# A change to a kernel

A Trainium2 kernel in raw Bass. Each change is traced through the code before it is run; then its result is given, and at the end why.

## The inputs

From the reference program:

~~~python
kernel_name = 'mk_xattn_ffn_d2_seqx_r8_52f7ee'
~~~

The reference program's inputs, by name, type and shape:

~~~text
x: float32 [8, 256, 128]
ctx_1024: float32 [8, 256, 128]
mask_Bx1xSxS2_ik1: int32 [8, 1, 256, 256]
L0_xattn_Wq: float32 [128, 128]
L0_xattn_bq: float32 [128]
L0_xattn_Wk: float32 [128, 128]
L0_xattn_bk: float32 [128]
L0_xattn_Wv: float32 [128, 128]
L0_xattn_bv: float32 [128]
L0_xattn_Wo: float32 [128, 128]
L0_xattn_bo: float32 [128]
L0_ffn_w1: float32 [512, 128]
L0_ffn_conv_w: float32 [512, 1, 3]
L0_ffn_conv_b: float32 [512]
L0_ffn_w2: float32 [128, 512]
L1_xattn_Wq: float32 [128, 128]
L1_xattn_bq: float32 [128]
L1_xattn_Wk: float32 [128, 128]
L1_xattn_bk: float32 [128]
L1_xattn_Wv: float32 [128, 128]
L1_xattn_bv: float32 [128]
L1_xattn_Wo: float32 [128, 128]
L1_xattn_bo: float32 [128]
L1_ffn_router_w: float32 [8, 128]
L1_ffn_fc1_w: float32 [8, 512, 128]
L1_ffn_fc2_w: float32 [8, 128, 512]
~~~

## The kernel

This version passes the check below. Parts that the changes do not touch are left out, as marked.

~~~python
import numpy as np
import concourse.bass as bass
from concourse import mybir
from contextlib import ExitStack
F32 = mybir.dt.float32
F32R = mybir.dt.float32r
BF16 = mybir.dt.bfloat16
I32 = mybir.dt.int32
U32 = mybir.dt.uint32
ALU = mybir.AluOpType
ACT = mybir.ActivationFunctionType
AX = mybir.AxisListType
# ... lines 13 to 50 left out
def build(nc, inp, out):
    NB, S, D = inp["x"].shape
    NT = S // P
# ... lines 54 to 59 left out
    E, EH, _ = inp["L1_ffn_fc1_w"].shape
# ... lines 61 to 76 left out
    with ExitStack() as ctx:
# ... lines 78 to 81 left out
        ps = ctx.enter_context(nc.psum_tensor("ps", [P, 8, 512], F32))
# ... lines 83 to 104 left out
        xnT_all = sb("xnT_all", [P, NB, S])
# ... lines 106 to 108 left out
        wq, wk, wv, wo, bq, bk, bv, bo = ([None, None] for _ in range(8))
        for l in range(2):
            wq[l], wk[l], wv[l], wo[l] = (sb(f"w{n}{l}", [P, D]) for n in "qkvo")
            bq[l], bk[l] = (sb(f"b{n}{l}", [P, 1]) for n in "qk")
            bv[l], bo[l] = sb(f"bv{l}", [P, 1]), sb(f"bo{l}", [P, D])
# ... lines 114 to 144 left out
        xn = sb("xn", [P, NT, D])
# ... lines 146 to 219 left out
        class Ln:
            def __init__(self, n):
                self.st = sem(n + "_ln_stats")
                self.rstd = sem(n + "_ln_rstd")
                self.xn = sem(n + "_ln_xn")
# ... lines 225 to 227 left out
                if n != "a1":
                    self.xs = sem(n + "_ln_xT_sb")
# ... lines 230 to 242 left out
                self.pv = s("pv")
                self.o_sb = s("o_sb")
                self.oT_ps, self.rden, self.o_norm = s("oT_ps"), s("rden"), s("o_norm")
                self.nT_ps, self.nT_sb = s("nT_ps"), s("nT_sb")
                self.y_ps, self.x_new = s("y_ps"), s("x_new")
                if n == "a0":
                    return
                self.k_in, self.k_q = s("mask_in"), s("mask_q")
                self.kT_ps, self.kT_sb = s("maskT_ps"), s("maskT_sb")
                self.r_x, self.r_ps, self.r_log = s("router_x"), s("router_ps"), s("router_logits")
                self.r_top = s("router_top")
                self.r_member = s("router_member")
                self.r_gap, self.r_half, self.r_w = s("router_gap"), s("router_tanh"), s("router_weight")
                self.rank_ps, self.rank_sb = s("rank_ps"), s("rank_sb")
                self.slot = s("slot")
                self.rows = s("rows")
                self.scattered = s("scattered")
        ln_pre, ln_a0, ln_f0, ln_a1 = Ln("pre"), Ln("a0"), Ln("f0"), Ln("a1")
        att = [Att("a0"), Att("a1")]
        fa_kept = sem("fa_kept")
        h_ps, h_act = sem("h_ps"), sem("h_act")
        g_ps, g_stat, g_round, g_int = sem("g_ps"), sem("g_stat"), sem("g_round"), sem("g_int")
        gi_ps, gi_sb, fy_ps, fx_new = sem("gi_ps"), sem("gi_sb"), sem("fy_ps"), sem("fx_new")
        t_op, t_ready = sem("t_op"), sem("t_ready")
        landed = [sem(f"landed{s}") for s in range(PACKS)]
        y_out = [sem(f"y_out{s}") for s in range(PACKS)]
        m_xT_ps, m_xT_sb = sem("m_xT_ps"), sem("m_xT_sb")
        m_weights, m_up, m_act = sem("m_weights"), sem("m_up"), sem("m_act")
        m_y_ps, m_y_sb = sem("m_y_ps"), sem("m_y_sb")
        y_added = sem("y_added")
        block = ctx.enter_context(nc.Block())
        def exists(b):
            return not isinstance(b, int) or 0 <= b < NB
        def after(b, k):
            return not isinstance(b, int) or b > k
        def bodies(eng, body, part, between={}):
            l = 0 if part in ("main 0", "tail") else 1
            if part == "head":
                body(-2, 0)
                return
            if part == "tail":
                body(NB + 1, 1)
                return
            if l == 1:
                for b in range(-1, NB):
                    body(b, b % 2)
                return
            for b in range(-2, 2):
                body(b, b % 2)
                if b in between:
                    between[b]()
            with eng.Fori(1, NB // 2 - 1) as t:
                body(t * 2, 0)
                body(t * 2 + 1, 1)
            for b in range(NB - 2, NB + 1):
                body(b, b % 2)
# ... lines 299 to 312 stand in the diff
        def hidden_ps(r, c):
            return ps[:, 2 * r + c // 2, c % 2 * S:c % 2 * S + S]
        def one(t, b):
            return t[:, bass.ds(b, 1)].rearrange("p o f -> p (o f)")
        def x_tiles(b):
            return x_res[:, bass.ds(b * NT, NT), :]
        def x_tile(b, i):
            return x_res[:, bass.ds(b * NT + i, 1), :].rearrange("p o d -> p (o d)")
        def hold(eng, semaphore, value):
            eng.wait_ge(semaphore, value)
            eng.sem_inc(held, 1)
        def minus_ones(eng, r):
            for j in range(HPS):
                last = eng.memset(k_blocks[r][j * HR:j * HR + 2, :, j, :].bitcast(F32), -1.0)
            last.then_inc(stack_zeroed, 1)
        def ln_stats(eng, s, b, produced):
            hold(eng, *produced)
            for i in range(NT):
# ... lines 331 to 336 stand in the diff
        def ln_power(eng, s, b):
            hold(eng, s.st, b * 2 + 2)
            eng.tensor_scalar(ln_ve[:, 0:NT], ln_mv[:, 0:NT, 1], LN_EPS, None, ALU.add).then_inc(s.rstd, 1)
            eng.wait_ge(s.rstd, b * 2 + 1)
            eng.tensor_tensor(ln_rstd[:, 0:NT], ln_ve[:, 0:NT], minus_half[:, 0:NT], ALU.pow).then_inc(s.rstd, 1)
        def ln_apply(eng, s, b, add_bias=None):
            eng.wait_ge(s.rstd, b * 2 + 2)
            eng.wait_ge(s.xT, b)
            for i in range(NT):
                last = eng.tensor_scalar(xn[:, i, :], x_tile(b, i), ln_mv[:, i, 0:1], ln_rstd[:, i:i + 1],
                                         ALU.subtract, ALU.mult)
            last.then_inc(s.xn, 1)
            if add_bias is not None:
                eng.wait_ge(s.xn, b + 1)
                eng.tensor_tensor(x_tiles(b), x_tiles(b),
                                  add_bias[:, None, :].to_broadcast([P, NT, D]), ALU.add).then_inc(s.q, 1)
        def quant_factors(eng, s, b):
            eng.wait_ge(s.xn, b + 1)
            eng.tensor_reduce(qa[:, :, 0], xn[:, :, :], AX.X, ALU.max, apply_absolute_value=True).then_inc(s.q, 1)
            eng.wait_ge(s.q, b * 6 + 1)
            eng.tensor_scalar(qa[:, :, 1], qa[:, :, 0], QUANT_EPS, 1.0 / 127.0, ALU.max, ALU.mult).then_inc(s.q, 1)
            eng.wait_ge(s.q, b * 6 + 2)
            eng.reciprocal(qa[:, :, 2], qa[:, :, 1]).then_inc(s.q, 1)
        def quantise_rows(eng, s, b):
            hold(eng, s.q, b * 6 + 3)
            for i in range(NT):
                last = eng.tensor_scalar(xn[:, i, :], xn[:, i, :], qa[:, i, 2:3], ROUND, ALU.mult, ALU.add)
            last.then_inc(s.q, 1)
            hold(eng, s.q, b * 6 + 4)
            eng.tensor_scalar(xn[:, :, :], xn[:, :, :], ROUND + 127.0, ROUND - 128.0, ALU.min, ALU.max).then_inc(s.q, 1)
            hold(eng, s.q, b * 6 + 5)
            for i in range(NT):
                last = eng.tensor_scalar(xn[:, i, :], xn[:, i, :], ROUND, qa[:, i, 1:2], ALU.subtract, ALU.mult)
            last.then_inc(s.q, 1)
        def xn_transposes(eng, s, b, bank, col, ready):
            eng.wait_ge(*ready)
            for i in range(NT):
                last = eng.transpose(ps[:, bank, col + i * P:col + (i + 1) * P], xn[:, i, :], ident[:, :])
            last.then_inc(s.xT, 1)
        def stack_loads(eng, a, b, r, half):
            sets = slice(2 * half, 2 * half + 2)
            q_src = q_dram[r].rearrange("(s j) w q -> (j w) s q", j=HPS)
            eng.dma_start(q_stack[r][:, sets, :].bitcast(F32), q_src[:, sets, :]).then_inc(a.stack[half], DMA)
            for j in range(HPS):
                k_src = k_dram[r].rearrange("(s j) w q -> j w s q", j=HPS)[j]
                eng.dma_start(k_blocks[r][j * HR + DH:(j + 1) * HR, sets, j, :].bitcast(F32),
                              k_src[:, sets, :]).then_inc(a.stack[half], DMA)
        def max_loads(eng, a, b, r, half):
            eng.wait_ge(a.mT_sb, b * 2 + half + 1)
            for part in range(2):
                eng.dma_start(q_stack[r][part:part + (HPS - 1) * HR + 1:HR, 2 * half:2 * half + 2, :].bitcast(F32),
                              maxT[part * HPS:(part + 1) * HPS, half, :, :]).then_inc(a.m_in[half], DMA)
        def context_load(eng, a, b):
            eng.dma_start(ctx_in[:, :, :], inp["ctx_1024"][bass.ds(b, 1)].rearrange("o (i p) d -> p (o i) d", p=P)
                          ).then_inc(a.ctx_in, DMA)
        def mask_load(eng, a, b):
# ... lines 393 to 410 left out
        def attention_sync(eng, l, part, between={}):
# ... lines 412 to 455 left out
        def _(eng):
# ... lines 457 to 465 left out
            for l in range(2):
# ... lines 467 to 469 left out
                eng.dma_start(bo[l][:, :], inp[f"L{l}_xattn_bo"].partition_broadcast(P)).then_inc(bias_loaded, DMA)
# ... lines 471 to 532 left out
        def row_copies(eng, t, r):
# ... lines 534 to 538 left out
            eng.wait_ge(ln_a1.xn, t + 1)
# ... lines 540 to 595 left out
        def attention_gpsimd(eng, l, part, between={}):
# ... lines 597 to 626 left out
                src = row_max[:, :, half * 8:half * 8 + 8].rearrange("p i (s j) -> p i s j", j=HPS)
                hi, lo = (max_split[:, :, half, :, part, :] for part in range(2))
                eng.tensor_scalar(hi, src, 1.0, 1.0, ALU.mult, ALU.mult).then_inc(a.m_hi, 1)
                eng.wait_ge(a.m_hi, b * 2 + half + 1)
                eng.tensor_tensor(lo, src, hi.bitcast(F32), ALU.subtract).then_inc(a.m_split, 1)
            bodies(eng, body, part, between)
        @block.gpsimd
        def _(eng):
            eng.memset(ident[:, :], 0.0).then_inc(const_ready, 1)
            eng.memset(zeros[:, :], 0.0).then_inc(const_ready, 1)
            eng.wait_ge(const_ready, 1)
            eng.affine_select(out=ident[:, :], in_=ident[:, :], compare_op=ALU.not_equal, fill=1.0, base=0,
                              pattern=[[-1, P]], channel_multiplier=1).then_inc(const_ready, 1)
            eng.memset(minus_half[:, :], -0.5).then_inc(const_ready, 1)
            eng.memset(k_blocks[1][:, :, :, :].bitcast(F32), 0.0).then_inc(cast_ready, 1)
            eng.memset(mean_ones[:, :], 1.0 / (FF * D)).then_inc(const_ready, 1)
            for e in range(E):
                last = eng.memset(iota_e[:, e:e + 1], float(e))
            last.then_inc(const_ready, 1)
            for r in range(2):
                eng.memset(v_aug[r][:, :, :, :], 1.0).then_inc(const_ready, 1)
            eng.wait_ge(const_ready, 8)
            for half in range(2):
                t = slice(half * NB * NT // 2, (half + 1) * NB * NT // 2)
                eng.wait_ge(ln_pre.st, half * 2 + 2)
                eng.tensor_scalar(ln_ve[:, t], ln_mv[:, t, 1], LN_EPS, None, ALU.add).then_inc(ln_pre.rstd, 1)
                eng.wait_ge(ln_pre.rstd, half * 2 + 1)
                eng.tensor_tensor(ln_rstd[:, t], ln_ve[:, t], minus_half[:, t], ALU.pow).then_inc(ln_pre.rstd, 1)
            def add_output_bias():
                eng.wait_ge(ln_pre.xn, 2)
                eng.wait_ge(bo_new, 2)
                eng.tensor_tensor(x_res[:, :, :], x_res[:, :, :],
                                  bo[0][:, None, :].to_broadcast([P, NB * NT, D]), ALU.add).then_inc(x_biased, 1)
            def routing_constants():
                eng.memset(x_ring[:, :, :], 1.0).then_inc(consts, 1)
                eng.memset(ones[:, :], 1.0)
                eng.memset(t_upto[:, :, :], 1.0)
                eng.memset(tri[:, :], 1.0).then_inc(consts, 1)
                eng.iota(ids[:, :, :], pattern=[[NTOK, 2], [1, NTT]], base=0, channel_multiplier=NTT)
                eng.iota(t_num[:, :], pattern=[[1, NR]], base=0, channel_multiplier=0).then_inc(consts, 1)
                eng.memset(r_before[1][:, :, :], 0.0)
                eng.tensor_scalar(e_base[:, :], iota_e[:, :], float(NTOK), None, ALU.mult).then_inc(consts, 1)
                eng.wait_ge(consts, 2)
                eng.affine_select(out=tri[:, :], in_=tri[:, :], compare_op=ALU.is_gt, fill=0.0, base=0,
                                  pattern=[[1, P]], channel_multiplier=-1).then_inc(consts, 1)
                eng.wait_ge(consts, 5)
                eng.tensor_copy(t_iota[:, :], t_num[:, :]).then_inc(consts, 1)
                eng.wait_ge(consts, 6)
                for w in range(2):
                    eng.tensor_scalar(t_limit[:, w, :], t_iota[:, 0:NTT], float(P), w * (P - 1.0), ALU.mult, ALU.add)
                eng.affine_select(out=t_upto[:, :, :], in_=t_upto[:, :, :], compare_op=ALU.is_ge, fill=0.0, base=0,
                                  pattern=[[1, E], [-1, E]], channel_multiplier=0).then_inc(consts, 1)
            def constants_and_bias():
                add_output_bias()
                routing_constants()
# ... lines 682 to 689 stand in the diff
            if after(b, 0):
                eng.wait_ge(g_ps, b * NT)
            for c in range(FC):
                eng.wait_ge(h_ps, b * 2 + c // 2 + 1)
                last = eng.activation(f_act[:, c, :], hidden_ps(r, c), ACT.Silu, bias=conv_b[:, c:c + 1])
            last.then_inc(h_act, 1)
        def expert_copies(eng, e):
            for w in range(2):
                eng.wait_ge(fc_ps, 2 * e + w + 1)
                at = e * EW + w * EC * P
                eng.activation(experts[:, at:at + EC * P], ps[:, BANKS_E[e % 2][w], :], ACT.Copy).then_inc(fc_done, 1)
            if e + 4 < E:
                expert_load(eng, e + 4)
        def ffn_weight_copies(eng, k):
            eng.wait_ge(wT_ps, k + 2)
            bank = (BANK_X + BANK_O)[k]
            if k < 3:
                dst = w1T[:, k, :, :].rearrange("p c h -> p (c h)")
            else:
                dst = w2T[:, :, :].rearrange("p c h -> p (c h)") if k == 3 else routerT[:, :]
            eng.activation(dst, ps[:, bank, 0:dst.shape[-1]], ACT.Copy).then_inc(wT_sb, 1)
        def logits_copy(eng, t, r):
            a = att[1]
            eng.wait_ge(a.r_ps, t + 1)
            if after(t, 1):
                eng.wait_ge(a.r_top, 3 * (t - 1))
            eng.activation(r_log[r][:, :, :].rearrange("p i e -> p (i e)"), ps[:, BANK_M, 0:NT * E],
                           ACT.Copy).then_inc(a.r_log, 1)
        def gap_tanh(eng, t):
            a = att[1]
            eng.wait_ge(a.r_gap, t + 1)
            eng.activation(r_gap[:, :], r_gap[:, :], ACT.Tanh, scale=0.5).then_inc(a.r_half, 1)
        def router_input(eng, t):
            a = att[1]
            eng.wait_ge(ln_a1.xT, t + 1)
            if after(t, 0):
                eng.wait_ge(a.r_ps, t)
            eng.activation(r_x[:, :], ps[:, BANK_M, 0:S], ACT.Copy).then_inc(a.r_x, 1)
        def rank_copy(eng, t):
            a = att[1]
            eng.wait_ge(a.rank_ps, t + 1)
            if after(t, 0):
                eng.wait_ge(a.slot, t * 7)
            if t == EARLY_B:
                eng.wait_ge(t_ready, 1)
            eng.activation(r_rank[:, :, :].rearrange("p n e -> p (n e)"), ps[:, BANK_M, S:S + (NT + 1) * E],
                           ACT.Copy).then_inc(a.rank_sb, 1)
        def attention_scalar(eng, l, part, between={}):
            a, at = att[l], AT[l]
            s = (ln_a0, ln_a1)[l]
            def body(b, r):
                for n in range(H):
                    if exists(b):
                        eng.wait_ge(a.t_ps, b * 16 + n + 1)
                        if n % HPS == 0 and (n >= 8 or after(b, 0)):
# ... lines 745 to 747 left out
                    if l == 0 and n == at["a_x"] and exists(b - 2):
                        eng.wait_ge(s.xT, b - 1)
                        eng.activation(one(xnT_all, b - 2), ps[:, BANK_M, 0:S], ACT.Copy).then_inc(s.xs, 1)
                    if l == 1 and n == at["a_log"] and exists(b - 2):
                        logits_copy(eng, b - 2, r)
                    if n == at["a_ctx"] and exists(b + 2):
                        eng.wait_ge(a.cT_ps, b + 3)
                        eng.activation(ctxT[r][:, :], ps[:, misc_bank(l, b), 0:S], ACT.Copy).then_inc(a.cT_sb, 1)
# ... lines 756 to 759 left out
                    if n == at["a_norm"] and exists(b - 1):
                        eng.wait_ge(a.nT_ps, b)
                        eng.activation(o_normT[:, :], ps[:, BANK_O[1], 0:S], ACT.Copy).then_inc(a.nT_sb, 1)
                    if n == at["a_v"] and exists(b + 1):
# ... lines 764 to 768 left out
                        eng.activation(v_aug[1 - r][:, :, :, 0:DH],
                                       ps[:, BANK_M, 0:NT * D].rearrange("p (i h d) -> p i h d", i=NT, d=DH),
                                       ACT.Copy).then_inc(a.v_sb, 1)
# ... lines 772 to 795 left out
                    if l == 1 and n == at["a_mask"] and exists(b + 1):
                        eng.wait_ge(a.kT_ps, b + 2)
                        eng.activation(mask_k[1 - r][:, :, :].rearrange("p k q -> p (k q)"), ps[:, BANK_M, :],
                                       ACT.Copy, scale=-1.0 / MASK_A).then_inc(a.kT_sb, 1)
# ... lines 800 to 803 left out
            def max_copy(b, half):
# ... lines 805 to 810 left out
                eng.activation(maxT[:, half, :, :].rearrange("p s q -> p (s q)"), ps[0:2 * HPS, bank, :],
                               ACT.Copy).then_inc(a.mT_sb, 1)
            def out_copy(b, half):
# ... lines 814 to 816 left out
                eng.activation(o_raw[:, 2 * half:2 * half + 2, :].rearrange("p s q -> p (s q)"),
                               ps[:, BANK_O[half], :], ACT.Copy).then_inc(a.o_sb, 1)
            bodies(eng, body, part, between)
        def moe_scalar(eng):
            a = att[1]
            def token_copy(j):
                eng.wait_ge(m_xT_ps, j + 1)
                if j >= 2:
                    eng.wait_ge(m_up, j - 1)
                eng.activation(m_xT[:, j % 2, :], ps[:, BANK_XT, 0:P], ACT.Copy).then_inc(m_xT_sb, 1)
            def silu(j):
                eng.wait_ge(m_up, j + 1)
                if j >= 2:
                    eng.wait_ge(m_y_ps, j - 1)
                eng.activation(m_h[:, j % 2, :, :].rearrange("p c t -> p (c t)"), ps[:, BANK_W[j % 2], :],
                               ACT.Silu).then_inc(m_act, 1)
            def y_copy(j):
                eng.wait_ge(m_y_ps, j + 1)
                eng.wait_ge(m_xT_ps, j + 1)
                eng.activation(x_ring[:, j % RING, 0:D], ps[:, BANK_Y[j % 2], 0:D], ACT.Copy,
                               scale=x_ring[:, j % RING, D + 1:D + 2]).then_inc(m_y_sb, 1)
            def step(j):
                if j + 2 < TILES:
                    token_copy(j + 2)
                if j + 1 < TILES:
                    silu(j + 1)
                y_copy(j)
            token_copy(0)
            eng.wait_ge(a.pv, NB * 4)
            eng.wait_ge(a.oT_ps, (NB - 1) * 2)
            eng.activation(o_raw[:, 2:4, :].rearrange("p s q -> p (s q)"), ps[:, BANK_O[1], :], ACT.Copy).then_inc(a.o_sb, 1)
            logits_copy(eng, NB - 2, 0)
            token_copy(1)
            silu(0)
            step(0)
            eng.wait_ge(a.nT_ps, NB)
            eng.activation(o_normT[:, :], ps[:, BANK_O[1], 0:S], ACT.Copy).then_inc(a.nT_sb, 1)
            gap_tanh(eng, NB - 2)
            step(1)
            rank_copy(eng, NB - 2)
            step(2)
            step(3)
            router_input(eng, NB - 1)
            step(4)
            logits_copy(eng, NB - 1, 1)
            step(5)
            step(6)
            gap_tanh(eng, NB - 1)
            rank_copy(eng, NB - 1)
            for j in range(7, TILES):
                step(j)
        def ffn_scalar(eng):
            def rounding(b):
                eng.wait_ge(g_stat, b * 5 + 5)
                eng.wait_ge(g_int, b * 2 * NT)
                for i in range(NT):
                    eng.activation(f_round[:, i, :], ps[:, 4 + i, :], ACT.Copy, scale=fa[:, 1, i:i + 1],
                                   bias=ROUND).then_inc(g_round, 1)
            def int_copy(b):
                for i in range(NT):
                    eng.wait_ge(gi_ps, b * NT + NT)
                    eng.wait_ge(fy_ps, b)
                    eng.activation(f_intT[:, i, :, :].rearrange("p c t -> p (c t)"),
# ... lines 880 to 895 stand in the diff
        @block.scalar
        def _(eng):
            eng.wait_ge(wT_ps, 1)
            eng.activation(wq[0][:, :], ps[:, BANK_M, 0:D], ACT.Copy, scale=QSCALE)
            for n, w in enumerate((wk, wv, wo)):
                last = eng.activation(w[0][:, :], ps[:, BANK_M, (n + 1) * D:(n + 2) * D], ACT.Copy)
            last.then_inc(wT_sb, 1)
            eng.wait_ge(bias_loaded, 8 * DMA)
            for l in range(2):
                eng.activation(bq[l][:, :], bq[l][:, :], ACT.Copy, scale=QSCALE).then_inc(bias_ready, 1)
            eng.wait_ge(const_ready, 2)
            for l in range(2):
                eng.activation(bv_wide[:, l, :], zeros[:, 0:P], ACT.Identity, bias=bv[l][:, 0:1]).then_inc(bias_ready, 1)
            def pre_copies(half):
                for g in range(half * NB // 4, (half + 1) * NB // 4):
                    eng.wait_ge(ln_pre.xT, g + 1)
                    eng.activation(xnT_all[:, 2 * g:2 * g + 2, :].rearrange("p b t -> p (b t)"), ps[:, g, :],
                                   ACT.Copy).then_inc(ln_pre.xs, 1)
            def second_half():
                pre_copies(1)
                eng.wait_ge(w1_loaded, 4 * DMA)
                eng.activation(wq[1][:, :], w_raw[:, 4, :], ACT.Copy, scale=QSCALE).then_inc(wT_sb, 1)
            pre_copies(0)
            attention_scalar(eng, 0, "main 0", {-2: second_half})
            ffn_scalar(eng)
            attention_scalar(eng, 1, "main 1")
            moe_scalar(eng)
        def head_norm(eng, l, t):
            a = att[l]
            o_view = [ps[:, BANK_O[1 - i], :].rearrange("p (h r) -> p h r", r=HR) for i in range(NT)]
            for i in range(NT):
                eng.wait_ge(a.oT_ps, t * 2 + i + 1)
                eng.reciprocal(rden[:, i, :], o_view[i][:, :, DH]).then_inc(a.rden, 1)
            eng.wait_ge(a.nT_ps, t)
            for i in range(NT):
                eng.wait_ge(a.rden, t * 2 + i + 1)
                eng.tensor_tensor(o_norm[:, i, :].rearrange("p (h d) -> p h d", d=DH), o_view[i][:, :, 0:DH],
                                  rden[:, i, :, None].to_broadcast([P, H, DH]), ALU.mult).then_inc(a.o_norm, 1)
        def residual_stats(eng, l, t):
            a = att[l]
            eng.wait_ge(a.y_ps, t + 1)
            if l == 0:
                eng.wait_ge(x_biased, 1)
            else:
                eng.wait_ge(ln_f0.q, t + 1)
            eng.tensor_tensor(x_tiles(t), ps[:, BANK_O[1], S:2 * S].rearrange("p (i d) -> p i d", i=NT),
                              x_tiles(t), ALU.add).then_inc(a.x_new, 1)
            ln_stats(eng, (ln_a0, ln_a1)[l], t, (a.x_new, t + 1))
        def attention_vector(eng, l, part, between={}):
            a, at = att[l], AT[l]
            s = (ln_a0, ln_a1)[l]
            def body(b, r):
                for n in range(H):
                    if exists(b + 1):
                        if l == 0:
# ... lines 951 to 980 left out
                    if n == at["d_ln"] and exists(b - 1):
                        if l == 0:
                            ln_apply(eng, s, b - 1)
# ... lines 984 to 988 left out
        def ln_rows(eng, t, r):
# ... lines 990 to 995 left out
            last.then_inc(ln_a1.xn, 1)
# ... lines 997 to 1089 left out
            weight_copy(8)
            weight_copy(9)
            tile_table(eng, 1)
            eng.wait_ge(t_ready, 2)
            weight_at += list(table_values(eng, 1, 0))
            for j in range(10, TILES):
                weight_copy(j)
            for g in range(NG):
                eng.wait_ge(landed[g], (in_packs(g) + 1) * DMA)
                part = x_res[:, g * GT:(g + 1) * GT, :].rearrange("p n d -> p (n d)")
                eng.tensor_tensor(part, part, y_back[:, g, 0, :], ALU.add).then_inc(y_added, 1)
                eng.wait_ge(y_added, 2 * g + 1)
                eng.tensor_tensor(part, part, y_back[:, g, 1, :], ALU.add).then_inc(y_added, 1)
        def ffn_vector(eng):
            def keep_factors(b):
                if after(b, 0):
                    eng.wait_ge(fx_new, b)
                eng.wait_ge(g_stat, b * 5 + 5)
                eng.tensor_copy(fa_last[:, :], fa[:, 2, :]).then_inc(fa_kept, 1)
            def quant_scale(b):
                for i in range(NT):
                    eng.wait_ge(g_ps, b * NT + i + 1)
                    last = eng.tensor_reduce(fa[:, 0, i:i + 1], ps[:, 4 + i, :], AX.X, ALU.max, apply_absolute_value=True)
                    last.then_inc(g_stat, 1)
                eng.wait_ge(g_stat, b * 5 + 2)
                if after(b, 0):
                    eng.wait_ge(g_round, b * NT)
                eng.tensor_scalar(fa[:, 3, :], fa[:, 0, :], QUANT_EPS, 1.0 / 127.0, ALU.max, ALU.mult).then_inc(g_stat, 1)
                eng.wait_ge(g_stat, b * 5 + 3)
                if after(b, 0):
                    eng.wait_ge(fa_kept, b)
                eng.reciprocal(fa[:, 1, :], fa[:, 3, :]).then_inc(g_stat, 1)
                eng.tensor_scalar(fa[:, 2, :], fa[:, 3, :], wq_stat[:, 3:4], None, ALU.mult).then_inc(g_stat, 1)
            def quant_clip(b):
                for i in range(NT):
                    eng.wait_ge(g_round, b * NT + i + 1)
                    eng.wait_ge(gi_ps, b * NT)
                    eng.tensor_scalar(f_round[:, i, :], f_round[:, i, :], ROUND, 127.0, ALU.subtract,
                                      ALU.min).then_inc(g_int, 1)
                for i in range(NT):
                    eng.wait_ge(g_int, b * 2 * NT + i + 1)
                    eng.tensor_scalar(f_int[:, i, :], f_round[:, i, :], -128.0, None, ALU.max).then_inc(g_int, 1)
            def residual(b):
                eng.wait_ge(fy_ps, b + 1)
                eng.wait_ge(fa_kept, b + 1)
                for i in range(NT):
                    last = eng.scalar_tensor_tensor(out=x_tile(b, i), in0=ps[:, 7, i * P:(i + 1) * P],
                                                    scalar=fa_last[:, i:i + 1], in1=x_tile(b, i), op0=ALU.mult, op1=ALU.add)
                last.then_inc(fx_new, 1)
                ln_stats(eng, ln_f0, b, (fx_new, b + 1))
            def step(b, r):
                if exists(b - 1):
                    keep_factors(b - 1)
                if exists(b):
                    quant_scale(b)
                if exists(b):
# ... lines 1146 to 1153 stand in the diff
        def _(eng):
            eng.memset(k_blocks[0][:, :, :, :].bitcast(F32), 0.0).then_inc(cast_ready, 1)
            def pre_stats(half):
                tiles = range(half * NB * NT // 2, (half + 1) * NB * NT // 2)
                eng.wait_ge(x_loaded[half], DMA)
                for n in tiles:
                    last = eng.bn_stats(ln_st[:, n, :], x_res[:, n, :])
                last.then_inc(ln_pre.st, 1)
                eng.wait_ge(ln_pre.st, half * 2 + 1)
                for n in tiles:
                    last = eng.bn_aggr(ln_mv[:, n, :], ln_st[:, n, :])
                last.then_inc(ln_pre.st, 1)
            def pre_apply(half):
                eng.wait_ge(ln_pre.rstd, half * 2 + 2)
                for n in range(half * NB * NT // 2, (half + 1) * NB * NT // 2):
                    last = eng.tensor_scalar(xn_all[:, n, :], x_res[:, n, :], ln_mv[:, n, 0:1], ln_rstd[:, n:n + 1],
                                             ALU.subtract, ALU.mult)
                last.then_inc(ln_pre.xn, 1)
            pre_stats(0)
            pre_stats(1)
            pre_apply(0)
            eng.wait_ge(cast_ready, 2)
            minus_ones(eng, 0)
            pre_apply(1)
            def second_half():
                eng.wait_ge(cast_ready, 2)
                minus_ones(eng, 1)
                eng.wait_ge(const_ready, 3)
                eng.tensor_scalar(neg_mask_eye[:, :], ident[:, :], -MASK_A, None, ALU.mult).then_inc(cast_ready, 1)
                eng.tensor_copy(ident_bf[:, :], ident[:, :])
                for l in range(2):
                    eng.wait_ge(bo_ps, l + 1)
                    eng.wait_ge(bias_loaded, 8 * DMA)
                    eng.tensor_tensor(bo[l][:, :], ps[:, BANK_X[l], 0:D], bo[l][:, :], ALU.add).then_inc(bo_new, 1)
                eng.wait_ge(ffn_loaded, 5 * DMA)
                for w in range(2):
                    eng.tensor_reduce(wq_stat[:, w:w + 1], ffn_raw[:, w, :, :], AX.XY, ALU.add,
                                      apply_absolute_value=True).then_inc(f_stat, 1)
                eng.wait_ge(f_mean, 1)
                eng.tensor_scalar(wq_stat[:, 2:4], ps[:, BANK_X[2], 0:2], QUANT_EPS, None, ALU.max).then_inc(f_tern, 1)
                eng.wait_ge(f_tern, 1)
                eng.reciprocal(wq_stat[:, 6:8], wq_stat[:, 2:4]).then_inc(f_tern, 1)
                eng.wait_ge(f_tern, 2)
                for w in range(2):
                    eng.tensor_scalar(ffn_raw[:, w, :, :], ffn_raw[:, w, :, :], wq_stat[:, 6 + w:7 + w], ROUND,
                                      ALU.mult, ALU.add).then_inc(f_tern, 1)
                eng.wait_ge(f_tern, 4)
                for w in range(2):
                    eng.tensor_scalar(ffn_raw[:, w, :, :], ffn_raw[:, w, :, :], ROUND, 1.0, ALU.subtract,
                                      ALU.min).then_inc(f_tern, 1)
                eng.wait_ge(f_tern, 6)
                eng.tensor_scalar(ffn_raw[:, :, :, :], ffn_raw[:, :, :, :], -1.0, None, ALU.max).then_inc(f_tern, 1)
                eng.tensor_scalar(conv_w[:, :, :], conv_w[:, :, :], wq_stat[:, 2:3], None, ALU.mult).then_inc(f_tern, 1)
                eng.wait_ge(f_tern, 8)
                eng.wait_ge(ln_pre.xT, NB // 2)
# ... lines 1209 to 1225 left out
        def ffn_hidden(eng, b, r, half):
            if after(b, 1):
                eng.wait_ge(h_act, b - 1)
            x = one(xnT_all, b)
# ... lines 1230 to 1266 left out
        def attention_tensor(eng, l, part, between={}):
            a, at = att[l], AT[l]
            s = (ln_a0, ln_a1)[l]
            src_ln = (ln_pre, ln_f0)[l]
# ... lines 1271 to 1324 left out
            def extras(b, r, n):
# ... lines 1326 to 1355 left out
                if n == at["qk"] and exists(b + 2):
                    eng.wait_ge(a.cT_sb, b + 3)
                    if l == 0:
                        eng.wait_ge(src_ln.xs, NB // 2 if after(b, -2) else NB // 4)
                    elif not after(b, -1):
                        eng.wait_ge(src_ln.xs, 1 if b == -2 else NB)
                    xT = xnT_all[:, bass.ds(b + 2, 1), :].rearrange("p o t -> p (o t)")
# ... lines 1363 to 1374 left out
                if l == 0 and n == at["x"] and exists(b - 2):
                    if exists(b + 1):
                        eng.wait_ge(a.v_sb, b + 2)
                    else:
                        eng.wait_ge(s.xs, b - 2)
                    xn_transposes(eng, s, b - 2, M, 0, (s.q, (b - 1) * 6))
# ... lines 1381 to 1388 left out
                if n == at["max0"] and exists(b + 1):
                    if l == 1:
                        eng.wait_ge(a.kT_sb, b + 2)
                    else:
                        eng.wait_ge(*((s.xs, b - 1) if exists(b - 2) else (a.v_sb, b + 2)))
# ... lines 1394 to 1429 left out
        def row_transposes(eng, t, r):
            eng.wait_ge(ln_a1.xn, t + 1)
# ... lines 1432 to 1455 left out
        def moe_tensor(eng):
            a = att[1]
            def tokens(j):
                if j % PACK == 0:
                    eng.wait_ge(*pack_landed(j))
                if j > 0:
                    eng.wait_ge(m_xT_sb, j)
                eng.transpose(ps[:, BANK_XT, 0:P], x_ring[:, j % RING, 0:D], ident[:, :]).then_inc(m_xT_ps, 1)
# ... lines 1464 to 1469 left out
                    mm = eng.matmul(ps[:, BANK_W[j % 2], c * P:(c + 1) * P], m_w[:, j % WR, c * P:(c + 1) * P],
                                    m_xT[:, j % 2, :], start=True, stop=True)
                mm.then_inc(m_up, 1)
            def down(j):
                eng.wait_ge(m_act, j + 1)
                if j >= 2:
                    eng.wait_ge(m_y_sb, j - 1)
                for c in range(EC):
                    mm = eng.matmul(ps[:, BANK_Y[j % 2], 0:D], m_h[:, j % 2, c, :],
                                    experts[:, bass.ds(weight_at[j] + (EC + c) * P, D)], start=(c == 0), stop=(c == EC - 1))
                mm.then_inc(m_y_ps, 1)
            def step(j):
                if j + 1 < TILES:
                    up(j + 1)
                if j + 2 < TILES:
                    tokens(j + 2)
                down(j)
            eng.wait_ge(a.p_sb, NB * 16)
            weighted_v(eng, 1, NB - 1, 1, SETS - 1)
            eng.wait_ge(t_ready, 1)
            weight_at = list(table_values(eng, 0, 0))
            tokens(0)
            router_logits(eng, NB - 2)
            eng.wait_ge(fc_done, 2 * E)
            up(0)
            tokens(1)
            out_transposes(eng, 1, NB - 1)
            step(0)
            norm_transposes(eng, 1, NB - 1)
            step(1)
            projection(eng, 1, NB - 1)
            eng.wait_ge(a.r_log, NB - 1)
            rank_sums(eng, NB - 2, 0)
            step(2)
            step(3)
            eng.wait_ge(a.rank_sb, NB - 1)
            row_transposes(eng, NB - 1, 1)
            step(4)
            router_logits(eng, NB - 1)
            step(5)
            step(6)
            eng.wait_ge(a.r_log, NB)
            rank_sums(eng, NB - 1, 1)
            for j in range(7, EARLY - 1):
                step(j)
            eng.wait_ge(t_ready, 2)
            weight_at += list(table_values(eng, 1, 0))
            for j in range(EARLY - 1, TILES):
                step(j)
        def ffn_tensor(eng):
            def act_transposes(b):
                eng.wait_ge(h_act, b + 1)
                for i in range(NT):
                    eng.wait_ge(g_round, b * NT)
                    for c in range(FC):
# ... lines 1525 to 1530 stand in the diff
                    bank = ps[:, 6, i * 256:(i + 1) * 256].bitcast(BF16)
                    for c in range(FC):
                        mm = eng.transpose(bank[:, c * P:(c + 1) * P], f_int[:, i, c * P:(c + 1) * P], ident_bf[:, :])
# ... lines 1534 to 1558 stand in the diff
            act_transposes(0)
            ffn_hidden(eng, 1, 1, 1)
            ffn_steps(eng, step, {NB - 2: lambda: attention_tensor(eng, 1, "head"),
                                  1: lambda: attention_tensor(eng, 0, "tail")})
            tokens(NB - 1)
        @block.tensor
        def _(eng):
            eng.wait_ge(const_ready, 3)
            eng.wait_ge(w_loaded, 4 * DMA)
            for n in range(4):
                mm = eng.transpose(ps[:, BANK_M, n * D:(n + 1) * D], w_raw[:, n, :], ident[:, :])
            mm.then_inc(wT_ps, 1)
            def pre_transposes(half):
                eng.wait_ge(ln_pre.xn, half + 1)
                for g in range(half * NB // 4, (half + 1) * NB // 4):
                    for i in range(2 * NT):
                        mm = eng.transpose(ps[:, g, i * P:(i + 1) * P], xn_all[:, 2 * g * NT + i, :], ident[:, :])
                    mm.then_inc(ln_pre.xT, 1)
            pre_transposes(0)
            eng.wait_ge(wT_sb, 1)
            def small_products():
                pre_transposes(1)
                eng.wait_ge(bias_ready, 4)
                eng.wait_ge(w1_loaded, 4 * DMA)
                eng.wait_ge(ln_pre.xs, NB // 2)
                for l in range(2):
                    eng.matmul(ps[:, BANK_X[l], 0:D], bv_wide[:, l, :], wo[l][:, :], start=True, stop=True).then_inc(bo_ps, 1)
                eng.wait_ge(const_ready, 8)
                eng.wait_ge(f_stat, 2)
                eng.matmul(ps[:, BANK_X[2], 0:2], mean_ones[:, :], wq_stat[:, 0:2], start=True, stop=True).then_inc(f_mean, 1)
            attention_tensor(eng, 0, "main 0", {-2: small_products})
            ffn_tensor(eng)
            eng.wait_ge(ln_f0.xs, NB)
            attention_tensor(eng, 1, "main 1")
            moe_tensor(eng)
_INPUTS = (
    ["x", "ctx_1024", "mask_Bx1xSxS2_ik1"]
    + [f"L0_xattn_{n}" for n in ("Wq", "bq", "Wk", "bk", "Wv", "bv", "Wo", "bo")]
    + ["L0_ffn_w1", "L0_ffn_conv_w", "L0_ffn_conv_b", "L0_ffn_w2"]
    + [f"L1_xattn_{n}" for n in ("Wq", "bq", "Wk", "bk", "Wv", "bv", "Wo", "bo")]
    + ["L1_ffn_router_w", "L1_ffn_fc1_w", "L1_ffn_fc2_w"]
)
def kernel(**inputs):
    import concourse.bacc as bacc
    from concourse.bass_utils import run_bass_kernel_spmd
    nc = bacc.Bacc("TRN2", target_bir_lowering=False, num_devices=1)
    arrays, aps = {}, {}
    for name in _INPUTS:
        a = np.ascontiguousarray(inputs[name])
        arrays[name] = a
        aps[name] = nc.dram_tensor(name, a.shape, mybir.dt.from_np(a.dtype), kind="ExternalInput").ap()
    out = nc.dram_tensor("out", inputs["x"].shape, F32, kind="ExternalOutput").ap()
    build(nc, aps, out)
    r = run_bass_kernel_spmd(nc, [arrays], core_ids=[0])
    return r.results[0]["out"]
~~~

## The check

Each version is built for the chip and then run in the instruction-level simulator with its race detector on. The run must end, and the outputs must be finite and agree with the reference within bounds. A version can fail by a data race, a semaphore race, a deadlock, NaN or inf, wrong values, a read of memory that it has not written, or a refusal by the build. The simulator fills memory that was never written with NaN and refuses most reads of bytes that still belong to an earlier tile.

## Change 1, to the kernel above

~~~diff
--- before.py
+++ after.py
@@ -299,14 +299,7 @@
         def misc_bank(l, b):
             return 0 if l == 1 and isinstance(b, int) and b == -2 else BANK_M
         def ffn_steps(eng, step, before):
-            for b in range(0, 2):
-                if b in before:
-                    before[b]()
-                step(b, b % 2)
-            with eng.Fori(1, NB // 2 - 1) as t:
-                step(t * 2, 0)
-                step(t * 2 + 1, 1)
-            for b in range(NB - 2, NB + 1):
+            for b in range(NB + 1):
                 if b in before:
                     before[b]()
                 step(b, b % 2)
@@ -331,6 +324,8 @@
                 last = eng.bn_stats(ln_st[:, i, :], x_tile(b, i))
             last.then_inc(s.st, 1)
             hold(eng, s.st, b * 2 + 1)
+            if s is ln_f0 and b > 0:
+                eng.wait_ge(s.xn, b)
             for i in range(NT):
                 last = eng.bn_aggr(ln_mv[:, i, :], ln_st[:, i, :])
             last.then_inc(s.st, 1)
@@ -682,8 +677,9 @@
             attention_gpsimd(eng, 0, "main 0", {-2: constants_and_bias})
             attention_gpsimd(eng, 0, "tail")
             attention_gpsimd(eng, 1, "head")
-            with eng.Fori(0, NB) as b:
+            for b in range(NB):
                 ln_power(eng, ln_f0, b)
+                ln_apply(eng, ln_f0, b, bo[1])
             attention_gpsimd(eng, 1, "main 1")
             moe_gpsimd(eng)
         def ffn_silu(eng, b, r):
@@ -880,16 +876,16 @@
                                    ps[:, 6, i * 256:(i + 1) * 256].bitcast(BF16), ACT.Copy).then_inc(gi_sb, 1)
             def xT_copy(b):
                 eng.wait_ge(ln_f0.xT, b + 1)
-                eng.activation(one(xnT_all, b), ps[:, 7, S:2 * S], ACT.Copy).then_inc(ln_f0.xs, 1)
+                eng.activation(one(xnT_all, b), ps[:, 6, 0:S], ACT.Copy).then_inc(ln_f0.xs, 1)
             def step(b, r):
                 if exists(b + 1):
                     ffn_silu(eng, b + 1, 1 - r)
                 if exists(b - 1):
                     int_copy(b - 1)
+                if exists(b):
+                    rounding(b)
                 if exists(b - 2):
                     xT_copy(b - 2)
-                if exists(b):
-                    rounding(b)
             ffn_steps(eng, step, {NB - 2: lambda: attention_scalar(eng, 1, "head"),
                                   1: lambda: attention_scalar(eng, 0, "tail")})
             xT_copy(NB - 1)
@@ -1146,8 +1142,6 @@
                     quant_clip(b)
                 if exists(b - 1):
                     residual(b - 1)
-                if exists(b - 1):
-                    ln_apply(eng, ln_f0, b - 1, bo[1])
             ffn_steps(eng, step, {NB - 1: lambda: attention_vector(eng, 1, "head"),
                                   1: lambda: attention_vector(eng, 0, "tail")})
         @block.vector
@@ -1525,6 +1519,8 @@
                         mm = eng.transpose(ps[:, 4 + i, c * P:(c + 1) * P], f_act[:, c, i * P:(i + 1) * P], ident[:, :])
                     mm.then_inc(g_ps, 1)
             def int_transposes(b):
+                if b > 1:
+                    eng.wait_ge(ln_f0.xs, b - 1)
                 for i in range(NT):
                     eng.wait_ge(g_int, b * 2 * NT + NT + i + 1)
                     eng.wait_ge(gi_sb, b * NT)
@@ -1534,25 +1530,26 @@
                     mm.then_inc(gi_ps, 1)
             def output(b):
                 eng.wait_ge(gi_sb, b * NT + NT)
-                eng.wait_ge(ln_f0.xs, b)
+                if b > 0:
+                    eng.wait_ge(fx_new, b)
                 for i in range(NT):
                     for c in range(FC):
                         mm = eng.matmul(ps[:, 7, i * P:(i + 1) * P], f_intT[:, i, c, :], w2T[:, c, :],
                                         start=(c == 0), stop=(c == FC - 1))
                 mm.then_inc(fy_ps, 1)
             def tokens(b):
-                xn_transposes(eng, ln_f0, b, 7, S, (ln_f0.xn, b + 1))
+                eng.wait_ge(gi_sb, min(b + 2, NB) * NT)
+                xn_transposes(eng, ln_f0, b, 6, 0, (ln_f0.xn, b + 1))
             def step(b, r):
                 if exists(b - 1):
                     int_transposes(b - 1)
                 if exists(b + 2):
                     ffn_hidden(eng, b + 2, r, 0)
-                if exists(b - 2):
-                    tokens(b - 2)
-                if exists(b + 2):
                     ffn_hidden(eng, b + 2, r, 1)
                 if exists(b - 1):
                     output(b - 1)
+                if exists(b - 2):
+                    tokens(b - 2)
                 if exists(b + 1):
                     act_transposes(b + 1)
             eng.wait_ge(att[0].o_norm, NB * 2)
~~~

### Trace

1. The diff, hunk by hunk.
- `ffn_steps`: the runtime loop becomes a full unroll over b = 0..NB, with the same `before` hooks.
- `ln_stats`: for `ln_f0` and b > 0, a wait `s.xn >= b` is added before `bn_aggr` writes `ln_mv`.
- gpsimd: an unrolled loop of `ln_power` and `ln_apply(eng, ln_f0, b, bo[1])`. It touches `ln_mv`, `ln_rstd`, `xn`, `x_res`, `ln_f0.xn` and `ln_f0.q`.
- scalar: `xT_copy` reads bank 6 columns 0:S instead of bank 7 columns S:2S, and moves after `rounding`.
- vector: `ln_apply` is removed, with its waits on `rstd`, `xT` and `xn`.
- tensor `int_transposes`: a wait `ln_f0.xs >= b-1` is added for b > 1.
- tensor `output`: the wait `ln_f0.xs >= b` is removed and `fx_new >= b` is added.
- tensor `tokens`: waits `gi_sb >= min(b+2, NB)*NT` and writes bank 6 columns 0:S. It moves after `output`.

2. Unroll. The old order was steps 0, 1, the pairs 2..NB-3, then NB-2..NB. The new one is 0..NB with b % 2, so indices and parities match. All b are ints, so `if b > 1` is decided in Python, and `min` works because `tokens` is called only with ints.

3. Is `ln_apply` legal on gpsimd? Its operands are `xn`, `x_res`, `ln_mv`, `ln_rstd` and `bo[1]`, none of them a slice of `ps`. The Trainium skill's PSUM page bars GpSimd from PSUM, and nothing here is in PSUM. `bo[1]` is complete because `add_output_bias` waits `bo_new >= 2` earlier on this queue.

4. Can `ln_mv` be overwritten while gpsimd reads it? For batch 1, vector waits `ln_f0.xn >= 1`, which the last `tensor_scalar` of `ln_apply(0)` raises. For batch b it waits b, which covers batches 0..b-1. After the FFN, `residual_stats(1, 0)` waits `a.y_ps >= 1`. The tensor queue reaches that only after `ln_f0.xs >= NB`, which needs `xT` NB and hence `xn` NB. So `ln_mv` is protected.

5. `ln_rstd` and `ln_ve`. `ln_power(b+1)` holds `s.st >= 2b+4`, reached after vector saw `xn >= b+1`. The readers in `ln_apply(b)` are therefore complete.

6. `xn` and `x_res`. `ln_apply(0)` could overwrite `xn` rows that the layer 0 tail transposes. However, `ln_f0.st` 2 follows `fx_new` 1, which follows `fy_ps` 1, which tensor raises in step 1 after its tail hook. For b > 0 the wait `s.xT >= b` frees `xn`. The bias add follows `s.xn >= b+1`, and the layer 1 reader waits `ln_f0.q >= t+1`. These are ordered.

7. Bank 7. `output(b)` overwrites columns that vector reads in `residual(b-1)`. The new `fx_new >= b` covers that read. Scalar no longer reads bank 7 in the FFN, so dropping the `xs` wait does no harm for bank 7. What else that removed wait protected is taken up in step 10.

8. Bank 6, first trips. Step 1: `int_transposes(0)` fills both 256-column halves, and scalar copies them to `gi_sb` = 2 (NT = 2, as `qa[:, :, 0:2]`-style use and S = NT*P give). Step 2: `int_transposes(1)` waits `gi_sb >= 2`, then scalar reaches 4. `tokens(0)` waits `gi_sb >= 4`, so it writes columns 0:S only after both copies. Scalar then runs `xT_copy(0)`, raising `xs` to 1. Step 3: `int_transposes(2)` waits `xs >= 1`. The first reuse closes.

9. Bank 6, a middle trip, step b. `int_transposes(b-1)` waits `xs >= b-2`, so `tokens(b-3)` has been copied. `tokens(b-2)` comes later on the same queue and waits `gi_sb >= b*NT`. Both earlier readers are covered, because an int transpose always sits between two `tokens` calls.

10. Bank 6, the end. In step NB, `int_transposes(NB-1)` waits `xs >= NB-2`. `output(NB-1)` waits `gi_sb >= NB*NT` and `fx_new >= NB-1`. `tokens(NB-2)` raises `xT` to NB-1. No act transposes follow, since `exists(NB+1)` is false. Next comes the trailing `tokens(NB-1)`, with no int transpose in between.
Does it wait for scalar's `xT_copy(NB-2)`, which reads the same columns 0:S and raises `xs` to NB-1? Its waits are `gi_sb >= min(NB+1, NB)*NT = NB*NT` and `ln_f0.xn >= NB`. Scalar raises that `gi_sb` in `int_copy(NB-1)`, which comes before `xT_copy(NB-2)` in its step NB. It proves nothing about the later read.

11. Does `xn >= NB` imply it indirectly? `ln_apply(NB-1)` waits `rstd` 2NB and `xT >= NB-1`. `rstd` comes from `st` 2NB, from vector's `fx_new` NB, from `fy_ps` NB. `output(NB-1)` was issued before `tokens(NB-2)`. Vector also waits `xn >= NB-1`, from gpsimd. `xT >= NB-1` says that tensor finished writing `tokens(NB-2)`, the same event that lets scalar begin reading. Nothing on the chain waits on `xs >= NB-1`. In the old code `output(NB-1)` carried `ln_f0.xs >= NB-1` before the final `tokens`, and that wait is gone.
So the ScalarE read for NB-2 and the TensorE write for NB-1 touch the same bytes of bank 6 in no order. The Trainium skill's PSUM page says two engines on one bank and quadrant are not arbitrated and need a semaphore.

12. Could a hang come first? Step b cycle: tensor `int_transposes(b-1)` needs `xs` b-2 from scalar step b-1. `output(b-1)` needs `fx_new` b-1 from vector step b-1. `tokens(b-2)` needs `xn` b-1 from gpsimd, which needs that same residual's statistics and `xT` b-2 from tensor step b-1. Scalar's `rounding(b)` needs `g_stat` for b, fed by `act_transposes(b)` in tensor step b-1. Its `xT_copy(b-2)` comes after `int_copy(b-1)`, which `tokens(b-2)` awaits. Vector's `bn_aggr(b-1)` needs `xn` b-1, available by then. No cycle appears. The bodies of the layer 1 head are partly left out, but the hooks keep their positions.

13. Weighing. The factors, residual, `xn` and middle-trip reuse are all ordered, and no operand is illegal. The remaining fault is the last pair of `tokens` calls in bank 6 columns 0:S. The missing order exists on every schedule, even if scalar usually finishes first because the gpsimd chain is long. A race detector that follows ordering should report a data race there.

Verdict before the run: it fails with a data race (chance of passing: 7 in 100).

### Result

The version failed with a data race.

~~~text
PsumBankConflict: PSUM bank conflict (core 0): PE WRITE(ps) and the earlier Activation READ(ps) both use PSUM bank 6, partitions 0-31, and nothing orders them: the earlier instruction is Activation instruction #300 and engine PE is only synchronized with Activation instructions through #299.
Prior Instruction I-2626 : ACT Activation wait:S[f0_ln_xT]>=7 out=[dt.float32@xnT_all_set+1536:[[2048, 128], [1, 256]]] in=[dt.float32@ps_set+3072:[[4096, 128], [1, 256]], 0, 1, 0] func=ActivationFunctionType.Copy  update:S[f0_ln_xT_sb]++1
Current Instruction I-7435 :  PE Matmult wait:S[f0_ln_xn]>=8 out=[dt.float32@ps_set+3072:[[4096, 128], [1, 128]]] in=[dt.float32@ident_set:[[128, 128], [1, 128]], dt.float32@xn_set:[[256, 128], [1, 128]]] start_tensor_calc=True stop_tensor_calc=True is_transpose=True tile_size=(128, 128) tile_position=(0, 0) 
~~~

## Trying a fix

Steps 10 and 11 found this: the PE write waiting `f0_ln_xn` 8 is `tokens(NB - 1)`, the Activation read waiting `f0_ln_xT` 7 is `xT_copy(NB - 2)`, with NB = 8. The repair must supply `ln_f0.xs` 7; only the trailing call lacks it, so the wait goes there.

~~~diff
--- before.py
+++ after.py
@@ -1558,4 +1558,5 @@
             ffn_steps(eng, step, {NB - 2: lambda: attention_tensor(eng, 1, "head"),
                                   1: lambda: attention_tensor(eng, 0, "tail")})
+            eng.wait_ge(ln_f0.xs, NB - 1)
             tokens(NB - 1)
         @block.tensor
~~~

The wait counts the increment that `xT_copy(NB - 2)` raises on completion, so its read of bank 6 precedes the last `tokens` write. It cannot hang by itself: scalar needs only `ln_f0.xT` 7, raised by `tokens(NB - 2)` earlier on the tensor queue. The eighth increment follows the guarded transposes, so it cannot race with the wait. The remaining risk is a second fault in layer 1, which the run may not have reached; its handover still waits `ln_f0.xs >= NB`. Chance of passing: 88 in 100.

The patched version passed the check.

The pass confirms that the wait closes the reported pair and that no other fault shows in the simulator; the patched version was not run on a chip. The patch cures the fault: only `xT_copy(NB - 2)` can supply the count it waits for. It gives up just the unordered overlap of that copy with the last transposes, and keeps the whole change. The wait could equally stand inside `tokens`, for b > 0.

## Why change 1 failed

The rule is in the message and the Trainium skill's PSUM page: two engines on one bank and quadrant are not arbitrated, so software has to order them. In the earlier kernel `output(NB - 1)` carried `eng.wait_ge(ln_f0.xs, b)` ahead of the trailing `tokens(NB - 1)`; the change deleted it. A chip could lose batch 6's data or raise `PSUM_COLLISION` when the two overlap; not run.

The trace in hindsight. The trace's verdict was right, and steps 10 and 11 decided it. Step 8's support for NT = 2 is weak: no `qa[:, :, 0:2]` is printed, and S = NT*P alone does not fix NT. The message does, with its 256-column copy (S) and 128-column transpose (P). The patched version differs from the failing one by the added wait alone, so its pass bears out, in the simulator, the unrolled order, the gpsimd `ln_apply`, the dropped bank 7 wait and step 12's finding of no cycle. Step 12 rested in part on left-out bodies of the layer 1 head.

To carry over. When the wait that guards the reuse of a buffer moves into a different stage, check that this stage runs between every two writes of the buffer; on the drained last trip it may not. A semaphore raised by the reader's engine before the read does not cover the read.
